# A change to a kernel

A Trainium2 kernel in raw Bass. Each change is traced through the code before it is run; then its result is given, and at the end why.

## The inputs

From the reference program:

~~~python
kernel_name = 'mk_adj_ffn_d1_adj_r2_be3e5a'
~~~

The reference program's inputs, by name, type and shape:

~~~text
x: float32 [3327, 256]
adj: float32 [3327, 3327]
L0_gnn_Wks: float32 [8, 256, 64]
L0_gnn_Wqs: float32 [8, 256, 64]
L0_gnn_Wvs: float32 [8, 256, 64]
L0_gnn_Wo: float32 [8, 64, 256]
L0_ffn_gw1: float32 [256, 128]
L0_ffn_gb1: float32 [128]
L0_ffn_gw2: float32 [128, 8]
L0_ffn_gb2: float32 [8]
L0_ffn_we1: float32 [8, 256, 512]
L0_ffn_be1: float32 [8, 512]
L0_ffn_we2: float32 [8, 512, 256]
L0_ffn_be2: float32 [8, 256]
~~~

## The kernel

This version passes the check below. Parts that the changes do not touch are left out, as marked.

~~~python
from contextlib import ExitStack
import concourse.bass as bass
from concourse import mybir
F32 = mybir.dt.float32
F16 = mybir.dt.float16
BF16 = mybir.dt.bfloat16
I32 = mybir.dt.int32
ALU = mybir.AluOpType
ACT = mybir.ActivationFunctionType
AX = mybir.AxisListType.X
P = 128
NODES = 3327
TILES = -(-NODES // P)
CHUNKS = TILES // 2
N = TILES * P
C = 2 * P
D = 256
KT = D // P
H, DK = 8, 64
# ... lines 20 to 23 left out
E, HID = 8, 512
MT = HID // P
TOP = 2
BIG = -(-(TOP * N - E) // C) + E
BLOCKS = 2 * BIG
# ... lines 29 to 31 left out
TABLES = sum(TABLE.values())
AT = H * DK // P
HI, LO = 0, 1
# ... lines 35 to 44 stand in the diff
assert sum(GROUPS) == TILES and NG % 2 == 0
MAXCOLS = 512
MAXBLOCKS = -(-N // MAXCOLS)
PIECE = 2 * N // H
WITH_GROUP = {6: (2, range(0, 1)), 7: (2, range(1, 3)), 8: (2, range(3, 5)), 1: (1, range(5, 7)),
# ... lines 50 to 55 left out
def by_twos(eng, body):
    for two in range(CHUNKS // 2):
# ... lines 58 to 69 stand in the diff
        s, work, stats = self.s, self.work[:, :, tiles], self.stats[:, tiles]
        v.wait_ge(s["stats"], tiles.stop)
        m0, q0, m1, q1 = (stats[:, :, i] for i in (1, 2, 4, 5))
        v.tensor_tensor(work[:, 1, :], m0, m1, ALU.add).then_inc(s["chain"], 1)
        v.tensor_tensor(work[:, 2, :], m0, m1, ALU.subtract).then_inc(s["chain"], 1)
        v.tensor_tensor(work[:, 3, :], q0, q1, ALU.add).then_inc(s["chain"], 1)
        v.wait_ge(s["chain"], n * 12 + 3)
        v.tensor_scalar(self.moments[:, tiles], work[:, 1, :], 0.5, None, ALU.mult).then_inc(s["chain"], 1)
        v.tensor_tensor(work[:, 4, :], work[:, 2, :], work[:, 2, :], ALU.mult).then_inc(s["chain"], 1)
        v.tensor_scalar(work[:, 0, :], work[:, 3, :], 1.0 / D, EPS, ALU.mult, ALU.add).then_inc(s["chain"], 1)
        v.wait_ge(s["chain"], n * 12 + 6)
        v.tensor_scalar(work[:, 1, :], work[:, 4, :], 0.25, None, ALU.mult).then_inc(s["chain"], 1)
        v.wait_ge(s["chain"], n * 12 + 7)
        v.tensor_tensor(work[:, 0, :], work[:, 0, :], work[:, 1, :], ALU.add).then_inc(s["moments"], 1)
    def reciprocal_deviation(self, v, n, tiles):
        s, work = self.s, self.work[:, :, tiles]
        v.wait_ge(s["std"], n + 1)
        v.reciprocal(work[:, 1, :], self.std[:, tiles]).then_inc(s["chain"], 1)
        v.wait_ge(s["chain"], n * 12 + 8)
        v.tensor_tensor(work[:, 2, :], work[:, 0, :], work[:, 1, :], ALU.mult).then_inc(s["chain"], 1)
        v.wait_ge(s["chain"], n * 12 + 9)
        v.tensor_tensor(work[:, 3, :], work[:, 2, :], work[:, 1, :], ALU.mult).then_inc(s["chain"], 1)
        v.wait_ge(s["chain"], n * 12 + 10)
        v.tensor_scalar(work[:, 4, :], work[:, 3, :], -0.5, 1.5, ALU.mult, ALU.add).then_inc(s["chain"], 1)
        v.wait_ge(s["chain"], n * 12 + 11)
        v.tensor_tensor(self.rstd[:, tiles], work[:, 4, :], work[:, 1, :], ALU.mult).then_inc(s["chain"], 1)
        v.wait_ge(s["chain"], n * 12 + 12)
    def deviation(self, a, n, tiles):
        a.wait_ge(self.s["moments"], n + 1)
        a.activation(self.std[:, tiles], self.work[:, 0, tiles], ACT.Sqrt).then_inc(self.s["std"], 1)
    def centre(self, v, c, i):
        v.wait_ge(self.s["xl"], c + 1)
        for u in range(2):
            v.tensor_scalar(self.xn[:, i, u, :], self.src[:, c * 2 + u, :], self.moments[:, bass.ds(c * 2 + u, 1)],
                            self.rstd[:, bass.ds(c * 2 + u, 1)], ALU.subtract, ALU.mult).then_inc(self.s["xn"], 1)
# ... lines 105 to 111 stand in the diff
        v.wait_ge(self.s["xh"], c + 1)
        v.tensor_tensor(self.xl[:, r], self.xn[:, i], self.xh[:, r], ALU.subtract).then_inc(self.s["xl"], 1)
    def turn(self, sp, c, i):
        r = c % self.buffers
        sp.wait_ge(self.s["xl"], c + 3)
        sp.dma_start_transpose(self.xT[:, bass.ds(c * 2, 2)].rearrange("p t a k n -> p (t a k) n"),
# ... lines 118 to 133 stand in the diff
        n = c + ahead
        use(c, c % 2, [lambda part=part: part(n, n % 2) for part in prepare] if n < CHUNKS else [])
def project(nc, x, adj, w_qk, w_v, eye, q_dram, K, K2, V, spare):
    with ExitStack() as ctx:
        def sb(name, shape, dt):
            return ctx.enter_context(nc.sbuf_tensor(name, shape, dt))
        def ps(name, shape, dt):
            return ctx.enter_context(nc.psum_tensor(name, shape, dt))
        def sem(name):
            return ctx.enter_context(nc.semaphore(name))
        x_all = spare[:, :].rearrange("p (t d) -> p t d", t=TILES)
        flat = K[:, :, :].rearrange("p h n -> p (h n)").bitcast(F32)
# ... lines 146 to 149 left out
        stats = sb("stats", [P, TILES, 6], F32)
        moments = sb("moments", [P, TILES], F32)
        std = sb("std", [P, TILES], F32)
        rstd = sb("rstd", [P, TILES], F32)
        work = sb("work", [P, 5, TILES], F32)
        xn = sb("xn", [P, 2, 2, D], F32)
        rows = sb("rows", [P, 2, 2, 2, D], F16)
        xT = sb("xT", [P, TILES, 2, KT, P], F16)
# ... lines 158 to 160 left out
        norm = {k: sem("norm_" + k) for k in ("stats", "moments", "chain", "std", "xn", "xh", "xl")}
        turned_in = [sem("norm_turned0"), sem("norm_turned1")]
        w_loaded, consts, split_in, adj_in = sem("w_loaded"), sem("consts"), sem("split_in"), sem("adj_in")
# ... lines 164 to 167 left out
        stored = [[sem(f"{what}_stored{half}") for what in ("q_hi", "q_lo", "k_hi", "k_lo")] for half in range(2)]
        block = ctx.enter_context(nc.Block())
        normal = Normalise(norm, turned_in, x_all, stats, xT, (xn, rows), (moments, std, rstd, work))
        @block.sync
        def _(sp):
            sp.dma_start(wqk32, w_qk).then_inc(w_loaded, 16)
            sp.dma_start(wv32, w_v).then_inc(w_loaded, 16)
# ... lines 175 to 177 left out
            for half in range(2):
                for done in stored[half]:
                    sp.sem_inc(done, 16)
            def store_chunk(c):
                for half in range(2):
                    pairs, heads = slice(half * 2, half * 2 + 2), slice(half * 4, half * 4 + 4)
                    sp.wait_ge(qk_free, c * PAIRS + half * 2 + 4)
                    for part in (HI, LO):
                        sp.dma_start(q_dram[part, pairs, :, c, :].rearrange("a d n -> d a n"),
                                     qk[0:DK, part, pairs, :]).then_inc(stored[half][part], 16)
                        sp.dma_start(K[part * DK:(part + 1) * DK, heads, bass.ds(c * C, C)],
                                     qk[DK:P, part, pairs, :].rearrange("d p (a n) -> d (p a) n", a=2)).then_inc(stored[half][2 + part], 16)
            normal.begin(sp)
            def load_piece(k):
                sp.dma_start(spare[:, bass.ds(k * PIECE, PIECE)], adj[k]).then_inc(adj_in, 16)
# ... lines 193 to 228 left out
            v.sem_inc(norm["xl"], 2)
# ... lines 230 to 297 left out
def attend(nc, adj, adj_t, eye, q_dram, K, K2, V, spare, att_dram, w_all, w_dram):
    with ExitStack() as ctx:
        def sb(name, shape, dt):
            return ctx.enter_context(nc.sbuf_tensor(name, shape, dt))
        def ps(name, shape, dt):
            return ctx.enter_context(nc.psum_tensor(name, shape, dt))
        def sem(name):
            return ctx.enter_context(nc.semaphore(name))
# ... lines 306 to 330 left out
        turned_in = [sem(f"turned_in{i}") for i in range(H // 2)]
# ... lines 332 to 419 left out
            def low_half(s, group):
                cols, i = GROUPS[group] * C, group % 2
                g.wait_ge(probs_done, s * NG + group + 3)
                g.tensor_tensor(prob_hl[:, i, LO, 0:cols], prob[:, i, 0:cols], prob_hl[:, i, HI, 0:cols],
                                ALU.subtract).then_inc(pool_lo_done, 1)
# ... lines 425 to 472 left out
            def low_half(s, g):
                n = s * NG + g
                cols = GROUPS[g] * C
                v.wait_ge(probs_done, n + 3)
                v.tensor_tensor(prob_hl[:, g % 2, LO, 0:cols], prob[:, g % 2, 0:cols], prob_hl[:, g % 2, HI, 0:cols],
                                ALU.subtract).then_inc(lo_done, 1)
# ... lines 479 to 582 left out
        def _(pe):
# ... lines 584 to 598 left out
            def score(s, u, h, parity, g, i):
# ... lines 600 to 610 left out
                if i == GROUPS[g] - 1:
                    last.then_inc(scores_done, 1)
            def weigh(s, u, h, g, i):
# ... lines 614 to 618 left out
                for tile in range(2):
# ... lines 620 to 622 left out
                    last = pe.matmul(outp[:, u, tile, 0:DK + 1], prob_hl[:, g % 2, LO, at], V[:, t, h, 0:DK + 1],
                                     start=False, stop=(t == TILES - 1), skip_group_check=True)
                if i == GROUPS[g] - 1:
                    last.then_inc(used, 1)
            pe.sem_inc(scores_done, 1)
            pe.sem_inc(used, 2)
# ... lines 629 to 639 left out
            def pair_of_steps(step, c, pair, parity, nxt, last):
# ... lines 641 to 646 left out
                for u in range(2):
                    s, _, h, _ = the_step(u)
                    for g in range(1, NG + 1):
                        ahead, blocks = WITH_GROUP.get(g, (0, ()))
# ... lines 651 to 664 left out
                            if g == 6 and i == 1:
                                max_blocks()
# ... lines 667 to 673 stand in the diff
        def ps(name, shape, dt):
            return ctx.enter_context(nc.psum_tensor(name, shape, dt))
        def sem(name):
            return ctx.enter_context(nc.semaphore(name))
        x1 = sb("x1", [P, TILES, D], F32)
        w1 = sb("w1", [P, 2, E, KT, HID], F16)
# ... lines 680 to 687 stand in the diff
        be2_sb = sb("be2_sb", [P, E, D], F32)
        before_sb = sb("before_sb", [P, E, E], F32)
        stats = sb("stats1", [P, TILES, 6], F32)
        moments = sb("moments1", [P, TILES], F32)
        std = sb("std1", [P, TILES], F32)
        rstd = sb("rstd1", [P, TILES], F32)
        work = sb("work1", [P, 5, TILES], F32)
# ... lines 695 to 701 left out
        rank = sb("rank", [P, TILES, E], F32)
        pick = sb("pick", [P, TILES, E], F32)
        comb = sb("comb", [P, TILES, E], F32)
# ... lines 705 to 711 stand in the diff
        rows = flat[:, 4 * D:(4 + 2 * ROWS) * D].bitcast(F16).rearrange("p (i u a d) -> p i u a d", i=ROWS, u=2, a=2)
        tables = sb("tables", [P, TABLES], F32)
        upper = sb("upper", [P, P], F16)
        ones = sb("ones", [P, P], F16)
        pick16 = sb("pick16", [P, TILES, E], F16)
        picked = sb("picked", [P, TILES, E], F32)
        product = sb("product", [P, TILES, E], F32)
# ... lines 719 to 729 left out
        weight = sb("weight", [P, TOP * TILES], F32)
        weight_hl = sb("weight_hl", [P, 2, TOP * TILES], F16)
        is_block = hid[:, :, :].rearrange("p u n -> p (u n)").bitcast(F16)[:, 0:TOP * TILES * BLOCKS].rearrange(
            "p (j b) -> p j b", b=BLOCKS)
        is_row = above[:, :, :, :, :].rearrange("p a t e f -> p (a t e f)").bitcast(F16).rearrange("p (j m) -> p j m", m=P)
        facts = xT_or_facts[:, 0:TOP * TILES * 4 * BLOCKS].rearrange("p (j a b) -> p j a b", a=4, b=BLOCKS)
        node = sb("node", [P, 3, BLOCKS], F32)
        source_i = sb("source_i", [P, BLOCKS], I32)
        target_i = sb("target_i", [P, BLOCKS], I32)
        block_weight = sb("block_weight", [P, BLOCKS], F32)
# ... lines 740 to 750 left out
        g2 = smallw[:, :, AT * D + KT * P:]
        hid_ps = ps("hid_ps", [P, 2, MT * C], F32)
        proj = ps("proj", [P, 2, 512], F32)
# ... lines 754 to 767 stand in the diff
        chain, exp_done = sem("gate_chain"), sem("exp_done")
        spare_set, zeroed, y_in, all_stored = sem("spare_set"), sem("zeroed"), [[sem(f"y_in{k}_{c}") for c in range(CHUNKS)] for k in range(TOP)], sem("all_stored")
        tables_in, tables_half = sem("tables_in"), sem("tables_half")
        pick_done, counted, experts_done, sorted_done, mapped, node_done = (
            sem("pick_done"), sem("counted"), sem("experts_done"), sem("sorted_done"), sem("mapped"), sem("node_done"))
        taken_in, taken_turned = [sem(f"taken_in{u}") for u in range(TAKEN)], [sem(f"taken_turned{u}") for u in range(2)]
        y_stored = [sem(f"y_stored{u}") for u in range(2)]
        biased_done, summed = sem("biased_done"), sem("summed")
        both, stored = sem("both"), sem("out_stored")
# ... lines 777 to 783 stand in the diff
            return tables[:, first:first + TABLE[name]]
        def load_y(engine, k):
            for c in range(CHUNKS):
                engine.dma_start(y_back[k][:, c * 2:c * 2 + 2, :],
                                 y_dram[k * N + c * C:k * N + (c + 1) * C].rearrange("(u p) d -> p u d", p=P)).then_inc(y_in[k][c], 16)
        def load_experts(engine, n, count):
            return [engine.value_load(experts_i[0:1, bass.ds(n + k, 1)], min_val=0, max_val=E - 1) for k in range(count)]
        def over_blocks(engine, blocks):
            blocks(0)
            with engine.Fori(1, BIG // 2 - 1) as two:
                blocks(two * 2)
            blocks(BIG - 2)
        def over_tiles(engine, body):
            for c in range(CHUNKS - 1):
                for u in range(2):
                    body(c * 2 + u, u)
# ... lines 800 to 805 stand in the diff
                sp.dma_start_transpose(attT_in[:, c % TURNED], att_dram[c].rearrange("t p a d -> (t p) (a d)")).then_inc(att_in[c % TURNED], 16)
# ... lines 807 to 819 stand in the diff
                u, slot = n % 2, n % TAKEN
                sp.wait_ge(taken_in[slot], (n // TAKEN + 1) * 32)
# ... lines 822 to 825 left out
            sp.wait_ge(all_stored, 1)
            load_y(sp, 0)
            for c in range(CHUNKS):
                sp.wait_ge(summed, c + 1)
                sp.dma_start(out[c * C:(c + 1) * C].rearrange("(u p) d -> p u d", p=P),
                             x1[:, c * 2:c * 2 + 2, :]).then_inc(stored, 16)
            sp.wait_ge(stored, 16 * CHUNKS)
        @block.gpsimd
        def _(g):
            g.memset(zeros[:, :], 0.0).then_inc(zeroed, 1)
# ... lines 836 to 841 stand in the diff
            def take(n):
                for h in range(2):
                    g.indirect_dma_start(taken[n % TAKEN][:, h, :], None, xn_dram[:, :],
# ... lines 845 to 861 left out
            for u in range(2):
                g.wait_ge(y_stored[u], 16 * BIG)
# ... lines 864 to 871 stand in the diff
                    v.wait_ge(proj_done, t + 1)
# ... lines 873 to 881 stand in the diff
                        ahead[u]()
# ... lines 883 to 889 stand in the diff
                ins.then_inc(chain, 1)
                v.wait_ge(chain, steps[0])
# ... lines 892 to 901 left out
            normal.wait_all(v)
            this = gate[:, :, :].unsqueeze(3).to_broadcast([P, TILES, E, E])
            other = gate[:, :, :].unsqueeze(2).to_broadcast([P, TILES, E, E])
            link(v.tensor_tensor(above[:, 0], other, this, ALU.is_gt))
            link(v.tensor_tensor(above[:, 1], other, this, ALU.is_equal))
# ... lines 907 to 912 stand in the diff
            v.wait_ge(exp_done, 2)
            link(v.tensor_tensor(comb[:, :, :], gate[:, :, :], pick[:, :, :], ALU.mult))
# ... lines 915 to 923 stand in the diff
            link(v.tensor_tensor(blocks_of[:, :, :], nodes.unsqueeze(2).to_broadcast([P, E, CHUNKS]),
                                 table("multiples").unsqueeze(1).to_broadcast([P, E, CHUNKS]), ALU.is_gt))
            link(v.tensor_reduce(blocks, blocks_of[:, :, :], AX, ALU.add))
# ... lines 927 to 933 left out
            v.sem_inc(experts_done, 1)
            link(v.tensor_scalar(first_place, begin, float(C), None, ALU.mult))
            link(v.tensor_tensor(logits[:, :, :], count_ps[:, 0], first_place.unsqueeze(1).to_broadcast([P, TILES, E]), ALU.add))
            for k in range(TOP):
                at = slice(k * TILES, (k + 1) * TILES)
# ... lines 939 to 948 stand in the diff
            link(v.tensor_tensor(column[:, :], place[:, :], row[:, :], ALU.subtract))
            link(v.tensor_scalar(column[:, :], column[:, :], 1.0 / P, None, ALU.mult))
            USES = TOP * TILES
            link(v.tensor_tensor(is_row, row[:, :].unsqueeze(2).to_broadcast([P, USES, P]),
                                 table("rows").unsqueeze(1).to_broadcast([P, USES, P]), ALU.is_equal))
            link(v.tensor_tensor(is_block[:, :, :], column[:, :].unsqueeze(2).to_broadcast([P, USES, BLOCKS]),
                                 table("blocks").unsqueeze(1).to_broadcast([P, USES, BLOCKS]), ALU.is_equal))
# ... lines 956 to 969 stand in the diff
            link(v.tensor_scalar(node[:, 2], table("blocks"), float(P), table("spare"), ALU.mult, ALU.add))
            link(v.tensor_tensor(node[:, 1], node[:, 1], node[:, 2], ALU.mult))
            link(v.tensor_tensor(node[:, 0], node[:, 0], node[:, 1], ALU.add))
            link(v.tensor_scalar(target_i[:, :], node[:, 0], 0.0, TOP * N + BLOCKS * P - 1.0, ALU.max, ALU.min))
            link(v.tensor_scalar(node[:, 1], node[:, 0], N - 0.5, float(-N), ALU.is_gt, ALU.mult))
# ... lines 975 to 980 stand in the diff
            def weigh(n, u, e):
                v.wait_ge(y_done, n + 3)
                v.tensor_tensor(biased[u], y_ps[:, u, :].rearrange("p (h d) -> p h d", h=2),
                                be2_sb[:, e, :].unsqueeze(1).to_broadcast([P, 2, D]), ALU.add).then_inc(biased_done, 1)
# ... lines 985 to 990 left out
            def blocks(n):
                experts = load_experts(v, n, 2)
                for u in range(2):
                    if not isinstance(n, int) or n + u + 1 < BIG:
# ... lines 995 to 1002 stand in the diff
                v.wait_ge(y_in[0][c], 16)
                v.tensor_tensor(a, a, y0, ALU.add).then_inc(both, 1)
                v.wait_ge(both, c + 1)
                v.wait_ge(y_in[1][c], 16)
# ... lines 1007 to 1027 stand in the diff
                    part()
                for u in range(2):
# ... lines 1030 to 1047 stand in the diff
                for m in range(MT):
                    ins = a.activation(hid[:, u, m * C:(m + 1) * C], hid_ps[:, u, m * C:(m + 1) * C], ACT.Gelu,
                                       bias=be1_sb[:, e, m:m + 1])
# ... lines 1051 to 1053 left out
                a.activation(hid_hl[:, u, HI, :], hid[:, u, :], ACT.Copy).then_inc(hid_hi, 1)
# ... lines 1055 to 1062 left out
            over_blocks(a, blocks)
            a.wait_ge(all_stored, 1)
            load_y(a, 1)
# ... lines 1066 to 1072 stand in the diff
                if t >= 2:
                    pe.wait_ge(x1_done, t - 1)
                for n, (ap, wp, k) in enumerate((ap, wp, k) for k in range(AT) for ap, wp in TERMS):
                    last = pe.matmul(proj[:, u, 0:D], attT_in[:, c % TURNED, ap * AT + k, u * P:(u + 1) * P], wo[:, wp, k, :],
                                     start=(n == 0), stop=(n == 3 * AT - 1))
                last.then_inc(proj_done, 1)
            def gate_chunk(c, i):
                normal.wait_turned(pe, c, i)
                for u in range(2):
                    for n, (wp, xp, k) in enumerate((wp, xp, k) for k in range(KT) for wp, xp in TERMS):
                        last = pe.matmul(relu_ps[:, u, 0:P], g1[:, wp, k, :], xT[:, c * 2 + u, xp, k, :],
                                         start=(n == 0), stop=(n == 3 * KT - 1))
                    last.then_inc(relu_in, 1)
                for u in range(2):
                    pe.wait_ge(relu_lo, c * 2 + u + 1)
                    for n, (rp, wp) in enumerate(TERMS):
                        last = pe.matmul(logit_ps[:, c * 2 + u, :], relu_hl[:, u, rp, :], g2[:, wp, :],
                                         start=(n == 0), stop=(n == 2))
                    last.then_inc(logit_done, 1)
            by_twos(pe, gate_chunk)
            gate_chunk(CHUNKS - 1, 0)
            pe.wait_ge(pick_done, 1)
            pe.wait_ge(consts, 1)
            pe.wait_ge(tables_half, 1)
            earlier, in_tile = count_ps[:, 0], count_ps[:, 1]
            pe.matmul(earlier, upper[:, :], pick16[:, :, :], start=True, stop=False, skip_group_check=True)
            pe.matmul(in_tile, ones[:, :], pick16[:, :, :], start=False, stop=True, skip_group_check=True)
            for back in range(1, TILES):
# ... lines 1101 to 1111 stand in the diff
                    for j, (wp, xp, k) in enumerate((wp, xp, k) for k in range(KT) for wp, xp in ((HI, HI), (HI, LO), (LO, HI))):
                        last = pe.matmul(hid_ps[:, u, m * C:(m + 1) * C], w1[:, wp, e, k, m * P:(m + 1) * P],
                                         takenT[:, u, :, xp, k, :], start=(j == 0), stop=(j == 3 * KT - 1))
                last.then_inc(hid_done, 1)
            def second(n, u, e):
                pe.wait_ge(hid_lo, n + 3)
                pe.wait_ge(biased_done, n + 1)
                for h in range(2):
                    for j, (hp, wp, k) in enumerate((hp, wp, k) for k in range(MT) for hp, wp in ((HI, HI), (HI, LO), (LO, HI))):
                        last = pe.matmul(y_ps[:, u, h * D:(h + 1) * D], hid_hl[:, u, hp, k * C + h * P:k * C + (h + 1) * P],
                                         w2[:, wp, e, k, :], start=(j == 0), stop=(j == 3 * MT - 1))
                last.then_inc(y_done, 1)
            pe.wait_ge(w_loaded, 64)
            pe.wait_ge(node_done, 1)
            pe.sem_inc(y_done, 2)
# ... lines 1127 to 1132 stand in the diff
            def blocks(n):
                more = not isinstance(n, int) or n + 2 < BIG
# ... lines 1135 to 1139 left out
                        first(n + u + 2, u, experts[u + 2])
                if more:
# ... lines 1142 to 1148 stand in the diff
    with (nc.sbuf_tensor("K", [P, H, N], F16) as K, nc.sbuf_tensor("K2", [P, 2, N], F16) as K2,
          nc.sbuf_tensor("V", [P, TILES, H, VW], F16) as V, nc.sbuf_tensor("spare", [P, 2 * N], F32) as spare):
        project(nc, x, adj, w_qk, w_v, eye, q_dram, K, K2, V, spare)
# ... lines 1152 to 1158 stand in the diff
    from concourse.bass_utils import run_bass_kernel_spmd
    f = {k: np.asarray(v) for k, v in inputs.items()}
    pad = N - NODES
    x = np.pad(f["x"], ((0, pad), (0, 0)))
    adj = np.pad(f["adj"], ((0, pad), (0, pad)))
    def pieces(a):
        a = a.reshape(CHUNKS, P, H, PIECE).transpose(0, 2, 1, 3).reshape(CHUNKS * H, P, PIECE)
        return np.pad(a, ((0, 1), (0, 0), (0, 0)))
    by_query = adj.reshape(CHUNKS, 2, P, N).transpose(0, 2, 1, 3)
    by_key = adj.reshape(CHUNKS, C, TILES, P).transpose(0, 3, 2, 1)
    w_qk = np.concatenate([f["L0_gnn_Wqs"], f["L0_gnn_Wks"]], axis=2).reshape(H, KT, P, 2 * DK).transpose(2, 1, 0, 3)
# ... lines 1170 to 1182 stand in the diff
        "eye": np.eye(P, dtype=np.float32),
        "before": np.tril(np.ones((E, E), np.float32), -1).reshape(1, E * E),
# ... lines 1185 to 1202 left out
~~~

## The check

Each version is built for the chip and then run in the instruction-level simulator with its race detector on. The run must end, and the outputs must be finite and agree with the reference within bounds. A version can fail by a data race, a semaphore race, a deadlock, NaN or inf, wrong values, a read of memory that it has not written, or a refusal by the build. The simulator fills memory that was never written with NaN and refuses most reads of bytes that still belong to an earlier tile.

## Change 1, to the kernel above

~~~diff
--- before.py
+++ after.py
@@ -35,10 +35,13 @@
 LOADS = ((0, 5), (5, 10), (10, CHUNKS))
 FIRST_TILES, OTHER_TILES = slice(0, 2 * LOADS[0][1]), slice(2 * LOADS[0][1], TILES)
 X_LOADS = ((0, 3), (3, 8), (8, CHUNKS))
-TURNED = 6
+TURNED = 8
 EXPERT = KT * HID + MT * D
-W_PIECE = -(-E * EXPERT // (CHUNKS * H))
+SMALL = AT * D + KT * P + E
+W_PIECE = -(-(E * EXPERT + SMALL) // (CHUNKS * H))
 ROWS = 4
+EARLY = 7
+EARLY_TILES, LATE_TILES = slice(0, 2 * EARLY), slice(2 * EARLY, TILES)
 GROUPS = [4, 3, 3, 3, 3, 3, 3, 4]
 FIRST = [sum(GROUPS[:g]) for g in range(len(GROUPS))]
 NG = len(GROUPS)
@@ -58,12 +61,12 @@
         for i in range(2):
             body(two * 2 + i, i)
 class Normalise:
-    def __init__(self, sems, turned_in, src, stats, xT, half, small, landings=16):
+    def __init__(self, sems, turned_in, src, stats, xT, half, small, rows_stored=None):
         self.s, self.turned_in, self.src, self.stats, self.xT = sems, turned_in, src, stats, xT
         self.xn, self.rows = half
         self.xh, self.xl = self.rows[:, :, :, HI, :], self.rows[:, :, :, LO, :]
         self.moments, self.std, self.rstd, self.work = small
-        self.landings, self.buffers = landings, len(turned_in)
+        self.rows_stored, self.buffers = rows_stored, len(turned_in)
     def stats_of(self, v, t):
         v.bn_stats(self.stats[:, t, :], self.src[:, t, :]).then_inc(self.s["stats"], 1)
     def variance(self, v, n, tiles):
@@ -105,7 +108,9 @@
     def high(self, a, c, i):
         r = c % self.buffers
         a.wait_ge(self.s["xn"], c * 2 + 2)
-        a.wait_ge(self.turned_in[r], self.landings * (c // self.buffers + 1))
+        a.wait_ge(self.turned_in[r], 16 * (c // self.buffers + 1))
+        if self.rows_stored and c >= self.buffers:
+            a.wait_ge(self.rows_stored[r], 16 * (c // self.buffers))
         a.activation(self.xh[:, r], self.xn[:, i], ACT.Copy).then_inc(self.s["xh"], 1)
     def low(self, v, c, i):
         r = c % self.buffers
@@ -118,16 +123,18 @@
                                self.rows[:, r].rearrange("p u a d -> p (u a d)")).then_inc(self.turned_in[r], 16)
     def begin(self, sp):
         for turned in self.turned_in:
-            sp.sem_inc(turned, self.landings)
+            sp.sem_inc(turned, 16)
     def wait_turned(self, pe, c, i):
-        pe.wait_ge(self.turned_in[c % self.buffers], self.landings * (c // self.buffers + 2))
+        pe.wait_ge(self.turned_in[c % self.buffers], 16 * (c // self.buffers + 2))
     def wait_all(self, engine):
         for r, turned in enumerate(self.turned_in):
-            engine.wait_ge(turned, self.landings * (1 + len(range(r, CHUNKS, self.buffers))))
+            engine.wait_ge(turned, 16 * (1 + len(range(r, CHUNKS, self.buffers))))
+            if self.rows_stored:
+                engine.wait_ge(self.rows_stored[r], 16 * len(range(r, CHUNKS, self.buffers)))
 TURNS = (CHUNKS - 3) // 2
 assert TURNS + 3 == H and all(2 * (2 * two + 4) * H >= TILES * (two + 1) for two in range(TURNS))
-def over_ahead(eng, prepare, use, ahead=2):
-    for c in range(ahead):
+def over_ahead(eng, prepare, use, ahead=2, prepared=0):
+    for c in range(prepared, ahead):
         for part in prepare:
             part(c, c % 2)
     for c in range(CHUNKS):
@@ -667,7 +674,7 @@
                         for i in range(GROUPS[g - 1]):
                             weigh(s, u, h, g - 1, i)
             written_out(pair_of_steps)
-def mix(nc, x, att_dram, xn_dram, y_dram, table_values, w_o, gw1, gb1, gw2, gb2, w_dram, be1, be2, before, out):
+def mix(nc, x, att_dram, xn_dram, y_dram, table_values, gb1, gb2, w_dram, be1, be2, before, out):
     with ExitStack() as ctx:
         def sb(name, shape, dt):
             return ctx.enter_context(nc.sbuf_tensor(name, shape, dt))
@@ -680,8 +687,7 @@
         w2 = sb("w2", [P, 2, E, MT, D], F16)
         stage1 = sb("stage1", [P, 2, KT, HID], F32)
         stage2 = sb("stage2", [P, 2, MT, D], F32)
-        small32 = sb("small32", [P, AT * D + KT * P + E], F32)
-        smallw = sb("smallw", [P, 2, AT * D + KT * P + E], F16)
+        smallw = sb("smallw", [P, 2, SMALL], F16)
         gb1_sb = sb("gb1_sb", [P, 1], F32)
         gb2_sb = sb("gb2_sb", [P, E], F32)
         be1_sb = sb("be1_sb", [P, E, MT], F32)
@@ -705,7 +711,8 @@
         gmax = sb("gmax", [P, 4, TILES], F32)
         xT_or_facts = sb("xT1", [P, max(TILES * 2 * KT * P, TOP * TILES * 4 * BLOCKS)], F16)
         xT = xT_or_facts[:, 0:TILES * 2 * KT * P].rearrange("p (t a k n) -> p t a k n", a=2, k=KT, n=P)
-        attT_in = xT_or_facts[:, 0:TURNED * 2 * AT * C].rearrange("p (s a n) -> p s a n", s=TURNED, n=C)
+        attT_in = w2[:, :, :, :, :].rearrange("p a e k n -> p (a e k n)")[:, 0:TURNED * 2 * AT * C].rearrange(
+            "p (s a n) -> p s a n", s=TURNED, n=C)
         above = sb("above", [P, 2, TILES, E, E], F32)
         flat = above[:, :, :, :, :].rearrange("p a t e f -> p (a t e f)")
         xn = flat[:, 0:4 * D].rearrange("p (i u d) -> p i u d", i=2, u=2)
@@ -754,14 +761,15 @@
         logit_ps = ps("logit_ps", [P, TILES, E], F32)
         count_ps = ps("count_ps", [P, 2, TILES, E], F32)
         relu_ps = proj
-        map_ps = proj[:, 0, 0:4 * BLOCKS]
+        map_ps = [proj[:, u, 0:2 * BLOCKS] for u in range(2)]
         y_ps = proj
         norm = {k: sem("norm1_" + k) for k in ("stats", "moments", "chain", "std", "xn", "xh", "xl")}
         turned_in = [sem(f"norm1_landed{r}") for r in range(ROWS)]
+        rows_stored = [sem(f"rows_stored{r}") for r in range(ROWS)]
         small_in, const_in = sem("small_in"), sem("const_in")
         x_in = [sem(f"x_in{i}") for i in range(len(X_LOADS))]
         att_in = [sem(f"att_in{i}") for i in range(TURNED)]
-        small_hi, small_lo, consts = sem("small_hi"), sem("small_lo"), sem("constsm")
+        consts = sem("constsm")
         w_loaded = sem("w_loaded")
         proj_done, x1_done = sem("proj_done"), sem("x1_done")
         relu_in, relu_hi, relu_lo, logit_done = sem("relu_in"), sem("relu_hi"), sem("relu_lo"), sem("logit_done")
@@ -777,7 +785,7 @@
         hid_done, gelu_done, hid_hi, hid_lo, y_done, y_ready = (
             sem("hid_done"), sem("gelu_done"), sem("hid_hi"), sem("hid_lo"), sem("y_done"), sem("y_ready"))
         block = ctx.enter_context(nc.Block())
-        normal = Normalise(norm, turned_in, x1, stats, xT, (xn, rows), (moments, std, rstd, work), 32)
+        normal = Normalise(norm, turned_in, x1, stats, xT, (xn, rows), (moments, std, rstd, work), rows_stored)
         def table(name):
             names = list(TABLE)
             first = sum(TABLE[n] for n in names[:names.index(name)])
@@ -800,6 +808,7 @@
             body(TILES - 2, 0)
         @block.sync
         def _(sp):
+            normal.begin(sp)
             for c in range(CHUNKS):
                 if c >= TURNED:
                     sp.wait_ge(proj_done, 2 * (c - TURNED) + 2)
@@ -807,13 +816,8 @@
             sp.wait_ge(zeroed, 1)
             sp.dma_start(xn_dram[N:N + P].rearrange("p (a n) -> p a n", a=2),
                          zeros[:, :].unsqueeze(1).to_broadcast([P, 2, D])).then_inc(spare_set, 16)
-            normal.begin(sp)
-            def store_rows(c, i):
-                normal.turn(sp, c, i)
-                sp.dma_start(xn_dram[bass.ds(c * C, C)].rearrange("(u p) n -> p u n", p=P),
-                             rows[:, c % ROWS].rearrange("p u a d -> p u (a d)")).then_inc(turned_in[c % ROWS], 16)
-            by_twos(sp, store_rows)
-            store_rows(CHUNKS - 1, 0)
+            for c in range(CHUNKS):
+                normal.turn(sp, c, c % 2)
             normal.wait_all(sp)
             sp.wait_ge(spare_set, 16)
             for n in range(BIG):
@@ -836,6 +840,10 @@
             g.wait_ge(zeroed, 1)
             g.memset(ones[:, :], 1.0).then_inc(consts, 1)
             g.wait_ge(consts, 1)
+            for c in range(CHUNKS):
+                g.wait_ge(norm["xl"], c + 3)
+                g.dma_start(xn_dram[bass.ds(c * C, C)].rearrange("(u p) n -> p u n", p=P),
+                            rows[:, c % ROWS].rearrange("p u a d -> p u (a d)")).then_inc(rows_stored[c % ROWS], 16)
             g.wait_ge(node_done, 1)
             normal.wait_all(g)
             g.wait_ge(spare_set, 16)
@@ -864,8 +872,6 @@
             g.sem_inc(all_stored, 1)
         @block.vector
         def _(v):
-            v.wait_ge(small_hi, 1)
-            v.tensor_tensor(smallw[:, LO, :], small32[:, :], smallw[:, HI, :], ALU.subtract).then_inc(small_lo, 1)
             for (first, end), loaded in zip(X_LOADS, x_in):
                 v.wait_ge(loaded, 16)
                 for t in range(2 * first, 2 * end):
@@ -873,9 +879,15 @@
                     v.tensor_tensor(x1[:, t, :], proj[:, t % 2, 0:D], x1[:, t, :], ALU.add).then_inc(x1_done, 1)
                     v.wait_ge(x1_done, t + 1)
                     v.bn_stats(stats[:, t, :], x1[:, t, :]).then_inc(norm["stats"], 1)
-            normal.variance(v, 0, slice(0, TILES))
-            normal.reciprocal_deviation(v, 0, slice(0, TILES))
-            v.sem_inc(norm["xl"], 2)
+                    if t == EARLY_TILES.stop - 1:
+                        normal.variance(v, 0, EARLY_TILES)
+                        normal.reciprocal_deviation(v, 0, EARLY_TILES)
+                        v.sem_inc(norm["xl"], 2)
+                    c, part = divmod(t - EARLY_TILES.stop, 2)
+                    if 0 <= c < ROWS:
+                        (normal.centre, normal.low)[part](v, c, c % 2)
+            normal.variance(v, 1, LATE_TILES)
+            normal.reciprocal_deviation(v, 1, LATE_TILES)
             def relu_low(c, i, ahead):
                 for u in range(2):
                     if ahead:
@@ -883,7 +895,7 @@
                     v.wait_ge(relu_hi, c * 2 + u + 1)
                     v.tensor_tensor(relu_hl[:, u, LO, :], relu[:, u, :], relu_hl[:, u, HI, :], ALU.subtract).then_inc(relu_lo, 1)
             v.wait_ge(const_in, 80)
-            over_ahead(v, (lambda c, i: normal.centre(v, c, i), lambda c, i: normal.low(v, c, i)), relu_low, ROWS)
+            over_ahead(v, (lambda c, i: normal.centre(v, c, i), lambda c, i: normal.low(v, c, i)), relu_low, ROWS, ROWS)
             steps = [0]
             def link(ins):
                 steps[0] += 1
@@ -907,6 +919,9 @@
             link(v.tensor_tensor(above[:, 1], above[:, 1], before_sb[:, :, :].unsqueeze(1).to_broadcast([P, TILES, E, E]), ALU.mult))
             link(v.tensor_tensor(above[:, 0], above[:, 0], above[:, 1], ALU.add))
             link(v.tensor_reduce(rank[:, :, :], above[:, 0], AX, ALU.add))
+            v.wait_ge(tables_in, 16)
+            link(v.tensor_scalar(pick16[:, :, :], rank[:, :, :], TOP - 0.5, None, ALU.is_lt))
+            v.sem_inc(pick_done, 1)
             link(v.tensor_scalar(pick[:, :, :], rank[:, :, :], 1.5, None, ALU.is_lt))
             link(v.tensor_reduce(gmax[:, 0, :], gate[:, :, :], AX, ALU.max))
             link(v.tensor_tensor(logits[:, :, :], gate[:, :, :], over_experts(gmax[:, 0, :]), ALU.subtract))
@@ -915,9 +930,6 @@
             link(v.tensor_reduce(gmax[:, 1, :], comb[:, :, :], AX, ALU.add))
             link(v.reciprocal(gmax[:, 2, :], gmax[:, 1, :]))
             link(v.tensor_tensor(comb[:, :, :], comb[:, :, :], over_experts(gmax[:, 2, :]), ALU.mult))
-            v.wait_ge(tables_in, 16)
-            link(v.tensor_scalar(pick16[:, :, :], rank[:, :, :], TOP - 0.5, None, ALU.is_lt))
-            v.sem_inc(pick_done, 1)
             v.wait_ge(counted, 1)
             nodes, blocks, begin, end, first_place = (counts[:, i, :] for i in range(5))
             link(v.tensor_reduce(nodes, count_ps[:, 1].rearrange("p t e -> p e t"), AX, ALU.add))
@@ -939,10 +951,6 @@
                 link(v.tensor_scalar(picked[:, :, :], rank[:, :, :], float(k), None, ALU.is_equal))
                 link(v.tensor_tensor(product[:, :, :], picked[:, :, :], logits[:, :, :], ALU.mult))
                 link(v.tensor_reduce(place[:, at], product[:, :, :], AX, ALU.add))
-                link(v.tensor_tensor(product[:, :, :], picked[:, :, :], comb[:, :, :], ALU.mult))
-                link(v.tensor_reduce(weight[:, at], product[:, :, :], AX, ALU.add))
-            link(v.tensor_scalar(weight_hl[:, HI], weight[:, :], 1.0, None, ALU.mult))
-            link(v.tensor_tensor(weight_hl[:, LO], weight[:, :], weight_hl[:, HI], ALU.subtract))
             link(v.tensor_copy(place_i[:, :], place[:, :]))
             link(v.tensor_scalar(row_i[:, :], place_i[:, :], P - 1, None, ALU.bitwise_and))
             link(v.tensor_copy(row[:, :], row_i[:, :]))
@@ -956,14 +964,9 @@
             link(v.tensor_tensor(facts[:, :, 0], is_block[:, :, :],
                                  table("uses").unsqueeze(2).to_broadcast([P, USES, BLOCKS]), ALU.mult))
             link(v.tensor_scalar(facts[:, :, 1], is_block[:, :, :], table("row"), None, ALU.mult))
-            for part in (HI, LO):
-                link(v.tensor_tensor(facts[:, :, 2 + part], is_block[:, :, :],
-                                     weight_hl[:, part].unsqueeze(2).to_broadcast([P, USES, BLOCKS]), ALU.mult))
             v.sem_inc(sorted_done, 1)
             v.wait_ge(mapped, 1)
-            facts_ps = map_ps.rearrange("p (a b) -> p a b", a=4)
-            link(v.tensor_scalar(node[:, 2], facts_ps[:, 2], 1.0, None, ALU.mult))
-            link(v.tensor_tensor(block_weight[:, :], node[:, 2], facts_ps[:, 3], ALU.add))
+            facts_ps = map_ps[0].rearrange("p (a b) -> p a b", a=2)
             link(v.tensor_scalar(node[:, 0], facts_ps[:, 0], float(P), float(-P), ALU.mult, ALU.add))
             link(v.tensor_tensor(node[:, 0], node[:, 0], facts_ps[:, 1], ALU.add))
             link(v.tensor_scalar(node[:, 1], facts_ps[:, 0], 0.5, None, ALU.is_lt))
@@ -975,6 +978,17 @@
             link(v.tensor_tensor(node[:, 0], node[:, 0], node[:, 1], ALU.add))
             link(v.tensor_scalar(source_i[:, :], node[:, 0], 0.0, N + P - 1.0, ALU.max, ALU.min))
             v.sem_inc(node_done, 1)
+            for k in range(TOP):
+                at = slice(k * TILES, (k + 1) * TILES)
+                link(v.tensor_scalar(picked[:, :, :], rank[:, :, :], float(k), None, ALU.is_equal))
+                link(v.tensor_tensor(product[:, :, :], picked[:, :, :], comb[:, :, :], ALU.mult))
+                link(v.tensor_reduce(weight[:, at], product[:, :, :], AX, ALU.add))
+            link(v.tensor_scalar(weight_hl[:, HI], weight[:, :], 1.0, None, ALU.mult))
+            link(v.tensor_tensor(weight_hl[:, LO], weight[:, :], weight_hl[:, HI], ALU.subtract))
+            for part in (HI, LO):
+                link(v.tensor_tensor(facts[:, :, 2 + part], is_block[:, :, :],
+                                     weight_hl[:, part].unsqueeze(2).to_broadcast([P, USES, BLOCKS]), ALU.mult))
+            v.sem_inc(sorted_done, 1)
             def low_half(n, u):
                 v.wait_ge(hid_hi, n + 1)
                 v.tensor_tensor(hid_hl[:, u, LO, :], hid[:, u, :], hid_hl[:, u, HI, :], ALU.subtract).then_inc(hid_lo, 1)
@@ -995,8 +1009,12 @@
                         low_half(n + u + 1, (u + 1) % 2)
                     weigh(n + u, u, experts[u])
             v.sem_inc(hid_lo, 2)
+            low_half(0, 0)
+            v.wait_ge(mapped, 2)
+            weights_ps = map_ps[1].rearrange("p (a b) -> p a b", a=2)
+            link(v.tensor_scalar(node[:, 2], weights_ps[:, HI], 1.0, None, ALU.mult))
+            link(v.tensor_tensor(block_weight[:, :], node[:, 2], weights_ps[:, LO], ALU.add))
             v.sem_inc(biased_done, 2)
-            low_half(0, 0)
             over_blocks(v, blocks)
             for c in range(CHUNKS):
                 a, y0, y1 = (rows_[:, c * 2:c * 2 + 2, :] for rows_ in (x1, *y_back))
@@ -1007,21 +1025,20 @@
                 v.tensor_tensor(a, a, y1, ALU.add).then_inc(summed, 1)
         @block.scalar
         def _(a):
-            a.dma_start(small32[:, 0:AT * D].rearrange("p (k n) -> p k n", k=AT), w_o).then_inc(small_in, 16)
-            a.dma_start(small32[:, AT * D:AT * D + KT * P].rearrange("p (k n) -> p k n", k=KT), gw1).then_inc(small_in, 16)
-            a.dma_start(small32[:, AT * D + KT * P:], gw2).then_inc(small_in, 16)
+            a.dma_start(smallw[:, :, :], w_dram[:, :, E * EXPERT:E * EXPERT + SMALL]).then_inc(small_in, 16)
             for (first, end), loaded in zip(X_LOADS, x_in):
                 tiles = slice(2 * first, 2 * end)
                 a.dma_start(x1[:, tiles, :], x.rearrange("(t p) d -> p t d", p=P)[:, tiles, :]).then_inc(loaded, 16)
-            a.wait_ge(small_in, 48)
-            a.activation(smallw[:, HI, :], small32[:, :], ACT.Copy).then_inc(small_hi, 1)
             a.dma_start(tables[:, :], table_values).then_inc(tables_in, 16)
             a.dma_start(gb1_sb[:, :], gb1).then_inc(const_in, 16)
             a.dma_start(gb2_sb[:, :], gb2.to_broadcast([P, E])).then_inc(const_in, 16)
             a.dma_start(be1_sb[:, :, :], be1).then_inc(const_in, 16)
             a.dma_start(be2_sb[:, :, :].rearrange("p e d -> p (e d)"), be2.to_broadcast([P, E * D])).then_inc(const_in, 16)
             a.dma_start(before_sb[:, :, :].rearrange("p e d -> p (e d)"), before.to_broadcast([P, E * E])).then_inc(const_in, 16)
-            normal.deviation(a, 0, slice(0, TILES))
+            normal.deviation(a, 0, EARLY_TILES)
+            for c in range(ROWS):
+                normal.high(a, c, c % 2)
+            normal.deviation(a, 1, LATE_TILES)
             a.wait_ge(const_in, 80)
             def relu_high(c, i, ahead):
                 for part in ahead:
@@ -1030,18 +1047,19 @@
                     a.wait_ge(relu_in, c * 2 + u + 1)
                     a.activation(relu[:, u, :], relu_ps[:, u, 0:P], ACT.Relu, bias=gb1_sb[:, 0:1])
                     a.activation(relu_hl[:, u, HI, :], relu_ps[:, u, 0:P], ACT.Relu, bias=gb1_sb[:, 0:1]).then_inc(relu_hi, 1)
-            over_ahead(a, (lambda c, i: normal.high(a, c, i),), relu_high, ROWS)
+            over_ahead(a, (lambda c, i: normal.high(a, c, i),), relu_high, ROWS, ROWS)
             for w, first in ((w1, 0), (w2, E * KT * HID)):
                 for part in (HI, LO):
                     a.dma_start(w[:, part].rearrange("p e k n -> p (e k n)"),
                                 w_dram[:, part, first:first + E * KT * HID]).then_inc(w_loaded, 16)
             a.wait_ge(chain, 3)
             a.activation(gate[:, :, :], logits[:, :, :], ACT.Exp).then_inc(exp_done, 1)
-            a.wait_ge(chain, 14)
+            a.wait_ge(chain, 15)
             a.activation(gate[:, :, :], logits[:, :, :], ACT.Exp).then_inc(exp_done, 1)
             a.wait_ge(tables_in, 16)
             a.activation(upper[:, :], table("upper"), ACT.Copy).then_inc(tables_half, 1)
             a.wait_ge(experts_done, 1)
+            a.wait_ge(sorted_done, 2)
             def gelus(n, u, e):
                 a.wait_ge(hid_done, n + 1)
                 a.wait_ge(hid_lo, n + 1)
@@ -1066,7 +1084,7 @@
         @block.tensor
         def _(pe):
             TERMS = ((HI, HI), (LO, HI), (HI, LO))
-            pe.wait_ge(small_lo, 1)
+            pe.wait_ge(small_in, 16)
             for t in range(TILES):
                 c, u = divmod(t, 2)
                 pe.wait_ge(att_in[c % TURNED], 16 * (c // TURNED + 1))
@@ -1101,11 +1119,14 @@
                 last = pe.matmul(earlier[:, back:, :], ones[:, :], pick16[:, 0:TILES - back, :], start=False,
                                  stop=(back == TILES - 1), skip_group_check=True)
             last.then_inc(counted, 1)
-            pe.wait_ge(sorted_done, 1)
-            for j in range(TOP * TILES):
-                last = pe.matmul(map_ps, is_row[:, j, :], facts[:, j].rearrange("p a b -> p (a b)"), start=(j == 0),
-                                 stop=(j == TOP * TILES - 1))
-            last.then_inc(mapped, 1)
+            def map_facts(half):
+                pe.wait_ge(sorted_done, half + 1)
+                for j in range(TOP * TILES):
+                    last = pe.matmul(map_ps[half], is_row[:, j, :],
+                                     facts[:, j, 2 * half:2 * half + 2].rearrange("p a b -> p (a b)"), start=(j == 0),
+                                     stop=(j == TOP * TILES - 1))
+                last.then_inc(mapped, 1)
+            map_facts(0)
             def first(n, u, e):
                 pe.wait_ge(taken_turned[u], (n - u) * 8 + 16)
                 for m in range(MT):
@@ -1127,6 +1148,7 @@
             experts = load_experts(pe, 0, 2)
             for n in range(2):
                 first(n, n, experts[n])
+            map_facts(1)
             carried = [pe.alloc_register(f"carried{k}") for k in range(2)]
             for k in range(2):
                 pe.reg_mov(carried[k], experts[k])
@@ -1142,7 +1164,7 @@
                     for k in range(2):
                         pe.reg_mov(carried[k], experts[2 + k])
             over_blocks(pe, blocks)
-def gat_moe(nc, x, adj, adj_t, w_qk, w_v, w_o, gw1, gb1, gw2, gb2, w_all, be1, be2, eye, before, table_values, out):
+def gat_moe(nc, x, adj, adj_t, w_qk, w_v, gb1, gb2, w_all, be1, be2, eye, before, table_values, out):
     q_dram = nc.dram_tensor("q_dram", [2, PAIRS, DK, CHUNKS, 2 * C], F16, kind="Internal").ap()
     w_dram = nc.dram_tensor("w_dram", [P, 2, CHUNKS * H * W_PIECE], F16, kind="Internal").ap()
     att_dram = nc.dram_tensor("att_dram", [CHUNKS, 2, P, 2, H * DK], F16, kind="Internal").ap()
@@ -1152,7 +1174,7 @@
         attend(nc, adj, adj_t, eye, q_dram, K, K2, V, spare, att_dram, w_all, w_dram)
     xn_dram = nc.dram_tensor("xn_dram", [N + P, 2 * D], F16, kind="Internal").ap()
     y_dram = nc.dram_tensor("y_dram", [TOP * N + BLOCKS * P, D], F32, kind="Internal").ap()
-    mix(nc, x, att_dram, xn_dram, y_dram, table_values, w_o, gw1, gb1, gw2, gb2, w_dram, be1, be2, before, out)
+    mix(nc, x, att_dram, xn_dram, y_dram, table_values, gb1, gb2, w_dram, be1, be2, before, out)
 def kernel(**inputs):
     import numpy as np
     import concourse.bacc as bacc
@@ -1170,13 +1192,14 @@
     w_v = f["L0_gnn_Wvs"].reshape(H, KT, P, DK).transpose(2, 1, 0, 3).reshape(P, KT, H * DK)
     w_o = f["L0_gnn_Wo"].reshape(AT, P, D).transpose(1, 0, 2)
     both_layers = [f["L0_ffn_we1"].reshape(E, KT, P, HID), f["L0_ffn_we2"].reshape(E, MT, P, D)]
-    flat = np.concatenate([w.transpose(2, 0, 1, 3).reshape(P, -1) for w in both_layers], axis=1)
+    gates = [f["L0_ffn_gw1"].reshape(KT, P, P).transpose(1, 0, 2).reshape(P, -1), f["L0_ffn_gw2"]]
+    flat = np.concatenate([w.transpose(2, 0, 1, 3).reshape(P, -1) for w in both_layers] + [w_o.reshape(P, -1)] + gates, axis=1)
     flat = np.pad(flat, ((0, 0), (0, (CHUNKS * H + 1) * W_PIECE - flat.shape[1])))
     by_piece = flat.reshape(P, CHUNKS * H + 1, W_PIECE).transpose(1, 0, 2)
     arrays = {
-        "x": x, "adj": pieces(by_query), "adj_t": pieces(by_key), "w_qk": w_qk, "w_v": w_v, "w_o": w_o,
-        "gw1": f["L0_ffn_gw1"].reshape(KT, P, P).transpose(1, 0, 2), "gb1": f["L0_ffn_gb1"].reshape(P, 1),
-        "gw2": f["L0_ffn_gw2"], "gb2": f["L0_ffn_gb2"].reshape(1, E),
+        "x": x, "adj": pieces(by_query), "adj_t": pieces(by_key), "w_qk": w_qk, "w_v": w_v,
+        "gb1": f["L0_ffn_gb1"].reshape(P, 1),
+        "gb2": f["L0_ffn_gb2"].reshape(1, E),
         "w_all": by_piece,
         "be1": f["L0_ffn_be1"].reshape(E, MT, P).transpose(2, 0, 1),
         "be2": f["L0_ffn_be2"].reshape(1, E * D),
~~~

### Trace

1. The hunks in order.
- Constants: `TURNED` 6 to 8, `SMALL`, larger `W_PIECE`, `EARLY` tile slices.
- `Normalise`: landings become 16, and `rows_stored` is added in `high` and `wait_all`.
- `over_ahead`: gains `prepared`.
- `mix` buffers: `small32` is gone, `attT_in` moves from `xT1` to `w2`, and `map_ps` becomes two PSUM views in `proj`.
- Sync: `begin` comes first and row stores leave. GpSimd: stores the rows.
- Vector: early normalisation for 14 tiles, `pick16` earlier, weights after `node_done`, `low_half(0, 0)` before `mapped` 2.
- Scalar: one small load, four early `high`, `chain` 15, `sorted_done` 2.
- Tensor: waits `small_in`, and `map_facts` runs in two halves.
- Host: small weights are appended to `w_all`.

2. Numbers: TILES = 26, CHUNKS = 13, C = 256, KT = 2, MT = 4, AT = 4. BIG = 26 + 8 = 34, BLOCKS = 68.

3. Does `attT_in` fit in `w2`? It needs 8*2*4*256 = 16384 F16 elements, and `w2` has 2*8*4*256 = 16384. The fit is exact. The first other writer of `w2` is the scalar queue's weight load, issued after `over_ahead(a, ...)`. Its last trip waits `relu_in` 26, incremented by gate matmuls that PE issues after every projection matmul. PE completes matmuls in order, so all reads of `attT_in` are over. Slot reuse: c = 8 waits `proj_done` 2, c = 12 waits 10, meaning chunk 4, which held slot 4.

4. Is the small load full and in place? E*EXPERT = 8*2048 = 16384 and SMALL = 1024+256+8 = 1288. W_PIECE = ceil(17672/104) = 170, and 104*170 = 17680, so the slice 16384:17672 is inside `w_dram`. The old last piece held expert data up to 16384 (103*158 = 16274), so all 104 pieces had to be stored. The host order is both layers, `w_o`, gw1, gw2, matching the `AT * D` and `AT * D + KT * P` offsets. One DMA increments `small_in` by 16 and PE waits 16. The stores and their final wait in `attend` are left out; `att_dram` is read at the same point, but for `w_dram` that wait is not visible.

5. Early normalisation on Vector. At t = 13 `variance(v, 0, ...)` waits stats 14, already issued. Chain increments are 7 in `variance` (3+3+1) and 5 in `reciprocal_deviation`, total 12; `moments` takes the remaining one. Call n = 1 waits 15, 18, 19, then 20 to 24, which agrees. Slices 0:14 and 14:26 are disjoint.
Then t = 14 gives centre(0), t = 15 low(0), and t = 21 low(3). centre(0) and centre(1) pass on `xl` 2. centre(2) needs 3, so low(0) has finished with `xn[0]`. Its tiles 4, 5 lie below 14.

6. Can this stall? low(0) waits `xh` 1. Scalar high(0) waits `xn` 2 and `turned_in[0]` 16, and Sync's `begin` is now first, so the attention loads do not delay it. Scalar issued all x and constant loads before `deviation`. Besides `small_in`, PE waits only `att_in` and `x1_done` here, so there is no cycle. `over_ahead(..., ROWS, ROWS)` skips the preparation of the first four chunks on both engines, then prepares from chunk 4.

7. Row buffers. high(4) waits `turned_in[0]` 32 (begin plus turn 0) and `rows_stored[0]` 16 (store 0). high(12) waits 64 and 48: turns 0, 4, 8 and three stores. The GpSimd store of chunk c waits `xl` c+3, which low(c) gives, and low waited for high. Each semaphore has one DMA in flight. `wait_turned` for c = 12 is 16*5 = 80, begin plus four turns.
`above` is rewritten only after `normal.wait_all(v)`, which covers stores as well. The gathers follow `normal.wait_all(g)`, so `xn_dram` is complete. Transposes remain on the Sync queue alone, and an ordinary GpSimd DMA beside them is no second transposing stream.

8. Is the chain threshold right? Formerly 14 was met at the logits subtraction. Counting back over above, above, mult, add, rank, pick, gmax and logits gives eight links, so six precede them in earlier code. The inserted `pick16` makes it 15. The second Exp overwrites `gate` after the gmax read and subtraction. `pick_done` rises after the link's wait. PE then fills `count_ps` while Vector stays in SBUF.

9. PSUM. `hid_ps` takes 4 banks, `proj` 2, `logit_ps` and `count_ps` one each: 8. Each `map_ps` half is 136 columns in its own `proj` bank, with its own start flag, so no group clears the other's bits. PE writes bank 1 after `sorted_done` 2, when Vector has finished bank 0. second(0) overwrites bank 0 and second(1) bank 1 only after `biased_done` 1, which comes with `v.sem_inc(biased_done, 2)`, after the linked reads of `weights_ps`.

10. Aliases living longer. `is_block` is in `hid` (7072 of 8192 bytes). Vector reads it for facts 2 and 3 after `node_done`. The first Gelu write to `hid` follows `a.wait_ge(sorted_done, 2)`, raised behind those linked reads. `is_row` is in `above` and `facts` in `xT1`, both now read by PE after gathers have begun. The placement of `taken` and `takenT` is left out; no printed line puts them there. `rank` and `comb` are separate tensors with no later writer shown. `node[:, 2]` is rewritten once nothing reads it.

11. Deadlock at the second map? Vector: `hid_lo` +2, low_half(0,0) waits `hid_hi` 1. Scalar's gelus(0) needs `experts_done`, `sorted_done` 2, `hid_done` 1 and `hid_lo` 1. PE runs first(0) and first(1) after `node_done`, needing only gathers and transposes, then map_facts(1), whose `sorted_done` 2 is already given. `mapped` reaches 2 and Vector goes on. second(0) waits `hid_lo` 3, given by low_half(0,0). The order closes.
`block_weight` is written before any `biased_done` increment beyond 2 could reach a consumer.

12. Space: `mix` loses 5152 bytes for `small32`; `attend` staging grows by 12 elements per piece buffer. Semaphores grow by four net (+4, +2, -2), on a count around 90 against the 256 on the core, of which some are reserved. Operands keep legal forms: F16 matmuls and one PSUM input per Vector instruction.

13. Weighing: no printed line yields a fault. The riskiest new access is Vector's late read of `is_block` under `hid`, closed by `a.wait_ge(sorted_done, 2)`. What remains open is the hidden placement of `taken` and `takenT` against `is_row` and `facts`, and the unseen `w_dram` wait. The forecast is a pass.

Verdict before the run: it passes the check (chance of passing: 82 in 100).

### Result

The version failed with a data race.

~~~text
PsumBankConflict: PSUM bank conflict (core 0): DVE READ(proj) and the earlier PE WRITE(proj) both use PSUM bank 4, partitions 0-31, and nothing orders them: the earlier instruction is PE instruction #21690 and engine DVE is only synchronized with PE instructions through #21672.
Prior Instruction I-41868 :  PE Matmult out=[dt.float32@proj_set:[[1024, 128], [1, 128]]] in=[dt.float16@xT1_set+384:[[14144, 128], [1, 128]], dt.float16@smallw_set+1152:[[2576, 128], [1, 128]]] start_tensor_calc=False stop_tensor_calc=True tile_size=(128, 128) tile_position=(0, 0)  update:S[relu_in]++1
Current Instruction I-40517 : DVE TensorTensor wait:S[proj_done]>=25 out=[dt.float32@x1_set+6144:[[6656, 128], [1, 256]]] in=[dt.float32@proj_set:[[1024, 128], [1, 256]], dt.float32@x1_set+6144:[[6656, 128], [1, 256]]] op=AluOpType.add  update:S[x1_done]++1
~~~

## Trying a fix

The Vector add that waits `proj_done` 25 is t = 24 (`x1` offset 24*256 = 6144) and reads `proj[:, 0]`. The earlier PE write is the last `relu_ps[:, 0]` matmul of `gate_chunk` 0; `relu_ps = proj`. Formerly chunk 0 turned only after the statistics of all 26 tiles, so `wait_turned` also meant that every projection had been read. With `EARLY_TILES`, low(0) runs at t = 15. PE's last projection waits only `x1_done` 24, which covers t up to 23, so the gate matmuls may overwrite both banks before t = 24 and t = 25 are read. PE must wait for all `TILES` of `x1_done` before its first gate matmul. One wait there covers both banks and keeps the early normalisation.

~~~diff
--- before.py
+++ after.py
@@ -1108,4 +1108,5 @@
                                          start=(n == 0), stop=(n == 2))
                     last.then_inc(logit_done, 1)
+            pe.wait_ge(x1_done, TILES)
             by_twos(pe, gate_chunk)
             gate_chunk(CHUNKS - 1, 0)
~~~

`x1_done` reaches 26 when the add of t = 25 ends, so both `proj` banks have been read before a gate matmul writes either. Vector gets there without any gate result: its four early chunks need only Scalar's `high`, whose first row buffers are released by `begin`. No cycle therefore appears. The remaining risk is a later fault that this one hid, mainly the left-out placement of `taken` and `takenT` beside the longer-lived `is_row` and `facts`. Chance of passing: 80 in 100.

The patched version stopped with an error in the simulator.

~~~text
RuntimeError: Attempt to update semaphore #130 y_done but uncleared and last updated by k_hi_stored1
~~~

### A second try, on top of the first

The run shows no bank conflict any more, so that fault is gone; one it hid now shows. `pe.sem_inc(y_done, 2)` hits number 130, last updated by `k_hi_stored1`, a semaphore of `project` that was never cleared. In `mix` the change adds four `rows_stored` and two `att_in`, and drops `small_hi` and `small_lo`: four more. Likely `mix` used to end on the last fresh numbers and now wraps round to the first ones freed, which on a reversed exit are `k_lo_stored1` and `k_hi_stored1`; the first would go to `hid_lo`, updated later. The repair must give back at least four semaphores. `y_in` holds 26: two chunks can share one if each wait counts both loads in full, which leaves 14 and keeps `TURNED` and `rows_stored`.

~~~diff
--- before.py
+++ after.py
@@ -775,5 +775,5 @@
         relu_in, relu_hi, relu_lo, logit_done = sem("relu_in"), sem("relu_hi"), sem("relu_lo"), sem("logit_done")
         chain, exp_done = sem("gate_chain"), sem("exp_done")
-        spare_set, zeroed, y_in, all_stored = sem("spare_set"), sem("zeroed"), [[sem(f"y_in{k}_{c}") for c in range(CHUNKS)] for k in range(TOP)], sem("all_stored")
+        spare_set, zeroed, y_in, all_stored = sem("spare_set"), sem("zeroed"), [[sem(f"y_in{k}_{c}") for c in range(0, CHUNKS, 2)] for k in range(TOP)], sem("all_stored")
         tables_in, tables_half = sem("tables_in"), sem("tables_half")
         pick_done, counted, experts_done, sorted_done, mapped, node_done = (
@@ -794,5 +794,5 @@
             for c in range(CHUNKS):
                 engine.dma_start(y_back[k][:, c * 2:c * 2 + 2, :],
-                                 y_dram[k * N + c * C:k * N + (c + 1) * C].rearrange("(u p) d -> p u d", p=P)).then_inc(y_in[k][c], 16)
+                                 y_dram[k * N + c * C:k * N + (c + 1) * C].rearrange("(u p) d -> p u d", p=P)).then_inc(y_in[k][c // 2], 16)
         def load_experts(engine, n, count):
             return [engine.value_load(experts_i[0:1, bass.ds(n + k, 1)], min_val=0, max_val=E - 1) for k in range(count)]
@@ -1019,8 +1019,8 @@
             for c in range(CHUNKS):
                 a, y0, y1 = (rows_[:, c * 2:c * 2 + 2, :] for rows_ in (x1, *y_back))
-                v.wait_ge(y_in[0][c], 16)
+                v.wait_ge(y_in[0][c // 2], 16 * min(2, CHUNKS - c // 2 * 2))
                 v.tensor_tensor(a, a, y0, ALU.add).then_inc(both, 1)
                 v.wait_ge(both, c + 1)
-                v.wait_ge(y_in[1][c], 16)
+                v.wait_ge(y_in[1][c // 2], 16 * min(2, CHUNKS - c // 2 * 2))
                 v.tensor_tensor(a, a, y1, ALU.add).then_inc(summed, 1)
         @block.scalar
~~~

`mix` now takes twelve fewer semaphores, eight below the count of the passing version, so no number of `project` should come round. Each pair waits 32, and chunk 12, alone in its pair, waits 16; every increment is counted, so two loads in flight on one semaphore are safe. All 13 loads of each `load_y` are issued without a wait on a sum, so nothing stalls. The numbering rests on inference, and the expert phase has not yet run under the change. Chance of passing: 78 in 100.

The patched version passed the check.

The run confirms that the patched version passes the check; it was not run on a chip. The `x1_done` wait cures the conflict, and fewer semaphores cure the stop at `y_done`. Why the numbers came round rests on left-out lines and is inferred; neither run shows how they are dealt out. On the second try's own numbering only three names of `mix`, `hid_lo`, `y_done` and `y_ready`, come round, so its "at least four" is a margin and not a shown minimum. Given up: the gate's overlap with the last two additions, and an even chunk's sum before its partner's loads land.

## Why change 1 failed

An engine may write a new tenant into a PSUM bank and quadrant that another engine has read only after a wait or a barrier that covers the old tenant's last reads. The late normalisation used to supply it through `wait_turned`. The Trainium skill's PSUM page says that a TensorE write and a VectorE read in one bank and quadrant together raise `PSUM_COLLISION`; a chip is exposed when the timing meets. The second rule, from the simulator's error: a semaphore number that an earlier semaphore left uncleared must not be updated under a new name.

The trace in hindsight. Step 9 fell short. It checked the `map_ps` and `y_ps` tenants of `proj`, but not `relu_ps = proj` against Vector's `v.tensor_tensor(x1[:, t, :], proj[:, t % 2, 0:D], ...)`. Step 5 placed low(0) at t = 15 and step 6 noted that PE waits `att_in` and `x1_done`, yet the one checked chain counts, slices and `xn`, and the other only stalls. Setting `pe.wait_ge(x1_done, t - 1)` beside `wait_turned(pe, 0, 0)` would have shown the gap.

Step 3 is right that PE's own order protects `attT_in`, but that says nothing about Vector's reads of `proj`.

Step 12 counted the net growth of four rightly, but weighed about 90 semaphores against the 256 on the core, of which some are reserved, as though `mix` stood alone. `project` and `attend` take numbers too, and the run refused one that `project` had left uncleared. The patched version passes with twelve fewer. Step 13's statement that no printed line yields a fault is false, since both sides of the bank conflict are printed, and its forecast falls with steps 9 and 12.

To carry over. When a producer phase is split so that its first results are released early, list what the old late release also implied, and check each aliased PSUM bank (here `relu_ps = proj`) for a wait covering the last reads of its previous tenant. Where numbers are not cleared between phases, count semaphores over all phases of the kernel, not for one phase alone.
